# A change to a kernel

A Trainium2 kernel in raw Bass. Each change is traced through the code before it is run; then its result is given, and at the end why.

## The inputs

From the reference program:

~~~python
kernel_name = 'mk_adaln_d2_jaxref_r8_0a7223'
~~~

The reference program's inputs, by name, type and shape:

~~~text
L0_attn_x: float32 [4, 512, 256]
L0_attn_Wq: float32 [256, 256]
L0_attn_Wkv: float32 [32, 256]
L0_attn_Wo: float32 [256, 256]
L0_ffn_router_weight: float32 [64, 256]
L0_ffn_router_bias: float32 [64]
L0_ffn_expert_bias: float32 [64, 256]
L0_c: float32 [4, 256]
L0_wmod: float32 [256, 1536]
L1_attn_Wq: float32 [2048, 256]
L1_attn_Wk: float32 [2048, 256]
L1_attn_Wv: float32 [2048, 256]
L1_attn_Wo: float32 [256, 2048]
L1_attn_gq: float32 [128]
L1_attn_gk: float32 [128]
L1_ffn_lut: float32 [16]
L1_ffn_gate_idx: int32 [688, 256]
L1_ffn_up_idx: int32 [688, 256]
L1_ffn_down_idx: int32 [256, 688]
L1_c: float32 [4, 256]
L1_wmod: float32 [256, 1536]
~~~

## The kernel

This version passes the check below. Parts that the changes do not touch are left out, as marked.

~~~python
from contextlib import ExitStack
import concourse.bass as bass
from concourse import mybir
F32 = mybir.dt.float32
F32R = mybir.dt.float32r
BF16 = mybir.dt.bfloat16
I32 = mybir.dt.int32
ALU = mybir.AluOpType
ACT = mybir.ActivationFunctionType
AX = mybir.AxisListType
P = 128
NB = 4
SEQ = 512
QT = SEQ // P
D = 256
KT = D // P
NH = 16
HD0 = 16
HD1 = 128
HG = 4
NG = NH // HG
ITEMS = HG * QT
ITEMS0 = NH * QT
NE = 64
TOPK = 8
INTER = 688
MT = -(-INTER // P)
LAST = INTER - (MT - 1) * P
LUT = 16
PIECE = INTER // 2
NMOD = 6
SA, CA, GA, SB, CB, GB = range(NMOD)
NEWTON = 3
# ... lines 34 to 36 left out
EPS = 1e-5
# ... lines 38 to 43 left out
GU = len(UNITS)
SLOTS0 = NG * GU
# ... lines 46 to 50 left out
S_BANKS = (0, 1, 4)
VALUE = TURN + 2
PRE = SLOTS0
PRE_LAG = -PRE - 1
# ... lines 55 to 60 stand in the diff
PT_TILES = PT_STEP * (QT - 1) + QT
SCORE_BANKS = (3, 4, 2)
class Chain:
    def __init__(self, eng, sem):
        self.eng, self.sem, self.base, self.n = eng, sem, 0, 0
    def begin(self, base):
        self.base, self.n = base, 0
# ... lines 68 to 70 left out
    def wait(self):
        self.eng.wait_ge(self.sem, self.base + self.n)
    def step(self, ins):
        self.mark(ins)
        self.wait()
def rsqrt_seed(dve, ch, y, t, v):
    ch.step(dve.tensor_scalar(t.bitcast(I32), v.bitcast(I32), 1, None, ALU.arith_shift_right))
    ch.mark(dve.tensor_scalar(y.bitcast(I32), t.bitcast(I32), -1.0, float(0x5F3759DF), ALU.mult, ALU.add))
def rsqrt_newton(dve, ch, y, t, v):
    ch.wait()
    ch.step(dve.tensor_tensor(t, y, y, ALU.mult))
    ch.step(dve.scalar_tensor_tensor(out=t, in0=t, scalar=-0.5, in1=v, op0=ALU.mult, op1=ALU.mult))
    ch.mark(dve.scalar_tensor_tensor(out=y, in0=t, scalar=1.5, in1=y, op0=ALU.add, op1=ALU.mult))
def at(s, lag, length):
    return [(s - lag - b * SLOTS0, b) for b in range(NB) if 0 <= s - lag - b * SLOTS0 < length]
def f32(ap):
    return ap.bitcast(F32)
def build(nc, a, out):
    x_v = a["x"].rearrange("b (t p) d -> p (b t) d", p=P)
    out_v = out.rearrange("b (t p) d -> p (b t) d", p=P)
# ... lines 91 to 96 stand in the diff
        def sem(name):
# ... lines 98 to 100 left out
        def sb(stack, name, shape, dt=F32):
            return stack.enter_context(nc.sbuf_tensor(name, shape, dt))
        bank = [top.enter_context(nc.psum_tensor(f"bank{i}", [P, 512], F32)) for i in range(8)]
# ... lines 104 to 111 left out
        hN = sb(top, "hN", [P, QT, D])
        hH = sb(top, "hH", [P, KT, SEQ], F32R)
        hL = sb(top, "hL", [P, KT, SEQ], F32R)
        hF = sb(top, "hF", [P, KT, SEQ])
# ... lines 116 to 127 stand in the diff
        qhi = sb(s0, "qhi", [P, 2, SEQ], BF16)
        qmi = sb(s0, "qmi", [P, 2, SEQ], BF16)
        qlo = sb(s0, "qlo", [P, 2, SEQ], BF16)
# ... lines 131 to 139 stand in the diff
        cT = sb(s0, "cT", [P, 2, KT, NB])
        sc = sb(s0, "sc", [P, 2, KT, VW])
        fH = sb(s0, "fH", [P, KT, SEQ], F32R)
# ... lines 143 to 152 stand in the diff
                              ((0, D), (D, P), (D + P, HD0), (D + P + HD0, D), (2 * D + P + HD0, NE)))
        ebias = sb(s0, "ebias", [NE, D])
        rbias = sb(s0, "rbias", [P, NE])
# ... lines 156 to 165 stand in the diff
        oH0 = sb(s0, "oH0", [P, KT, SEQ], F32R)
        oL0 = sb(s0, "oL0", [P, KT, SEQ], F32R)
        lg = sb(s0, "lg", [P, QT, NE])
        ex = sb(s0, "ex", [P, QT, NE + 1])
        rest = sb(s0, "rest", [P, QT, NE])
# ... lines 171 to 204 stand in the diff
        s1.close()
        s2 = ExitStack()
        sg = sb(s2, "sg", [P, 2, SEQ])
# ... lines 208 to 215 stand in the diff
        cols = bank[4][:, 0:2 * 4 * KT * NB].rearrange("p (c i k b) -> p c i k b", c=2, i=4, k=KT)
        def gate(tile, kind, b):
            return tile[:, kind, bass.ds(b, 1), :]
        def mm3(pe, o, wH, wL, mH, mL, start, stop):
            pe.matmul(o, wL, mH, start=start, stop=False)
            pe.matmul(o, wH, mL, start=False, stop=False)
            return pe.matmul(o, wH, mH, start=False, stop=stop)
        class Norm:
# ... lines 224 to 227 left out
            def dve_part(self, part, dve, ch, b, tiles=QT, at=0, carry=False):
# ... lines 229 to 249 left out
                else:
                    ch.wait()
                    dve.scalar_tensor_tensor(out=nb, in0=mv[:, 0:tiles, 0], scalar=-1.0, in1=y, op0=ALU.mult,
                                             op1=ALU.mult).then_inc(self.st, 1)
# ... lines 254 to 266 stand in the diff
                    for t in range(QT):
                        last = pe.transpose(bank[first + k][:, t * P:(t + 1) * P], self.xn[:, t, k * P:(k + 1) * P],
# ... lines 269 to 276 left out
            def act_high(self, act, b, high):
                for k in range(KT):
                    act.wait_ge(self.hm, b * KT + k + 1)
                    act.activation(high[:, k, :], self.hf[:, k, :], ACT.Copy).then_inc(self.hi, 1)
            def dve_low(self, dve, b, high, low):
                for k in range(KT):
                    dve.wait_ge(self.hi, b * KT + k + 1)
                    dve.tensor_tensor(low[:, k, :], self.hf[:, k, :], f32(high[:, k, :]), ALU.subtract).then_inc(self.lo, 1)
            def wait_turned(self, eng, b):
                eng.wait_ge(self.tp, (b + 1) * KT)
            def wait_read(self, eng, b):
# ... lines 288 to 295 stand in the diff
        norm_f1 = Norm("norm_f1", 3, hN, hF, sm)
# ... lines 297 to 300 left out
        silu_c, cols_pe, cols_ready, rows_pe, rows_ready, gates_saved, gates_loaded, ebg_ready = map(
# ... lines 302 to 305 left out
        qkv_pe, q_scaled, q_split, q_stored, k_low, k_read, v_read = map(
            sem, ("qkv_pe", "q_scaled", "q_split", "q_stored", "k_low", "k_read", "v_read"))
        dchain = [sem(f"dve_chain{i}") for i in range(6)]
        q_loaded = [sem(f"q_loaded{g}") for g in range(NG)]
        s0_pe, max0, nm_turned, nm_ready, st_pe, exp0, pv0, o_copied, o_turned, oev0 = map(
            sem, ("scores0", "max0", "negmax_turned", "negmax_ready", "scoresT0", "exp0",
                  "pv0", "o_copied", "o_turned", "o0_ready"))
        ot_pe, ot_hi, ot_lo, y0_pe = map(sem, ("oT_pe", "oT_hi", "oT_lo", "y0_pe"))
        r_pe, r_nmax, r_exp, r_w, r_tp, r_wT, r_y, r_read = map(
# ... lines 315 to 322 stand in the diff
        s1_pe, max1, exp1, nrm1, t1_pe, ev1, pv1, o1_hi, o1_lo, y1_pe, x1_add = map(
            sem, ("scores1", "max1", "exp1", "normed1", "turned1", "pT1_ready", "pv1", "o1_hi", "o1_lo",
# ... lines 325 to 331 left out
        def vector_carrier(dve):
            dve.memset(pad[:, carriers[0]:carriers[0] + 1], 0.0)
            carriers[0] += 1
# ... lines 335 to 362 left out
        def _(sp):
# ... lines 364 to 390 left out
            def load_negmax(b, g):
                sp.wait_ge(nm_turned, b * NG + g + 1)
# ... lines 393 to 398 stand in the diff
            for b in range(NB):
# ... lines 400 to 409 left out
                    load_q(b + 1, 0)
# ... lines 411 to 440 stand in the diff
                    sp.dma_start(out_v[:, bass.ds(b * QT + 2 * t2, 2), :], xb(b, 2 * t2, 2)).then_inc(stored, 16)
            sp.wait_ge(stored, NB * 2 * 16)
        @block.gpsimd
        def _(pool):
# ... lines 445 to 468 left out
            for tile, i, kind in ((gate0, 0, GA0), (gate0, 1, GC0), (gate1, 0, GA1), (gate1, 1, GB1)):
                pool.dma_start(tile[:, i, :, :].rearrange("p b d -> p (b d)"),
                               gates[kind].to_broadcast([P, NB * D])).then_inc(gates_loaded, 16)
            pool.wait_ge(gates_loaded, 6 * 16)
# ... lines 473 to 478 stand in the diff
                        pool.wait_ge(y0_gated, b * 2 + t2 + 1)
                        pool.tensor_tensor(xb(b, 2 * t2, 2), xb(b, 2 * t2, 2), yg0[:, t2, :, :], ALU.add).then_inc(x0_add, 1)
                elif n == 25:
                    norm_f0.wait_turned(pool, b)
                    for t2 in range(2):
                        rows = hN[:, 2 * t2:2 * t2 + 2, :]
# ... lines 485 to 501 left out
            jobs += [(a["idx_down"][m * P:min((m + 1) * P, INTER), :], min(P, INTER - m * P), D, 2 * KT * INTER + m * D)
                     for m in range(MT)]
# ... lines 504 to 509 stand in the diff
                if i:
# ... lines 511 to 518 left out
                pool.dma_start(wffn_saved[:, to:to + cols], gacc[:, 0:cols]).then_inc(gat_dma, 16)
# ... lines 520 to 526 stand in the diff
            strips += [(2 * KT * INTER + j * (MT * D // 2), wdH[:, j * MT // 2:(j + 1) * MT // 2, :],
                        wdL[:, j * MT // 2:(j + 1) * MT // 2, :]) for j in range(2)]
            for i, (frm, hi, lo) in enumerate(strips):
                cols = INTER if i < 2 * KT else MT * D // 2
                raw = wraw[:, 0:cols]
# ... lines 532 to 541 left out
        def _(act):
# ... lines 543 to 549 left out
            def pre0(n, b):
# ... lines 551 to 568 left out
                elif n == 12:
                    act.wait_ge(qkv_pe, b * (KT + 2) + KT + 1)
                    act.wait_ge(k_read, b)
                    act.activation(khi[:, :], bank[6][:, :], ACT.Copy).then_inc(k_hi, 1)
# ... lines 573 to 581 stand in the diff
            act.wait_ge(cols_pe, 1)
# ... lines 583 to 587 left out
            act.wait_ge(cols_pe, 2)
            copy_cols(1, 4)
            act.wait_ge(cols_ready, 4)
            def after0(n, b):
                last = b == NB - 1
                if n == 4:
                    act.wait_ge(y0_pe, b * 2)
# ... lines 595 to 604 stand in the diff
                    else:
                        act.wait_ge(rows_pe, 2)
                    norm_f0.act_mod(act, b)
# ... lines 608 to 618 stand in the diff
                        act.activation(ex[:, t, 0:NE], lg[:, t, :], ACT.Exp, bias=rsm[:, 0, t:t + 1],
                                       accum_out=rsm[:, 1, t:t + 1]).then_inc(r_exp, 1)
# ... lines 621 to 630 stand in the diff
                elif n == 59:
                    if not last:
                        act.wait_ge(h1_stored, b * 32)
                    norm_a1.act_high(act, b, hH2 if last else hH)
                elif n == 62:
                    norm_a1.wait_ready(act, b)
# ... lines 637 to 652 stand in the diff
                    w = SEQ - k * P
                    act.wait_ge(st_pe, b * SLOTS0 + i + 1)
# ... lines 655 to 665 left out
                for n, b in at(s, PRE_LAG, PRE):
                    if b:
# ... lines 668 to 685 stand in the diff
                    dst = (qT, kT)[u % 2][:, :, t * P:(t + 1) * P]
                    act.activation(dst, bank[u % 3][:, :].rearrange("p (h t) -> p h t", h=HG), ACT.Copy,
                                   scale=1.0 if u % 2 else gqk[:, 2:3]).then_inc(tr_act, 1)
                for s in range(ITEMS + LAG1 + 2):
                    i = s - LAG1
                    if 0 <= i < ITEMS:
                        h, t = i // QT, i % QT
                        act.wait_ge(t1_pe, it * ITEMS + i + 1)
                        act.wait_ge(pv1, it * HG + max(h - 1, 0))
                        tiles = pT1[:, h % 2, :].rearrange("p (a q) -> p a q", q=P)
                        act.activation(tiles[:, t:t + PT_STEP * t + 1:PT_STEP, :],
                                       bank[5 + i % 2][:, 0:(t + 1) * P].rearrange("p (k q) -> p k q", q=P),
                                       ACT.Copy).then_inc(ev1, 1)
                    if s < ITEMS:
                        i = s
                        n = (i % QT + 1) * P
                        act.wait_ge(max1, it * ITEMS + i + 1)
                        act.wait_ge(t1_pe, it * ITEMS + max(i - 3, 0))
                        act.activation(probs[:, i % 4, 0:n], bank[SCORE_BANKS[i % 3]][:, 0:n], ACT.Exp,
                                       bias=negmax[:, i:i + 1], accum_out=sums[:, i:i + 1]).then_inc(exp1, 1)
                    if norm and s == NORM_PARTS:
                        norm_f1.act_scale(act, 0, 1)
                    i = s - LAG1 - 2
                    if i >= 0 and i % QT == QT - 1:
                        h = i // QT
# ... lines 711 to 725 stand in the diff
                    act.wait_ge(f_h, b * MT + max(m - 1, 0))
# ... lines 727 to 743 left out
        def _(dve):
# ... lines 745 to 779 left out
            dve.scalar_tensor_tensor(out=gffn[VW:2 * VW, 0:D], in0=bank[3][VW:2 * VW, D:2 * D], scalar=1.0, in1=gb,
                                     op0=ALU.add, op1=ALU.mult).then_inc(rows_ready, 1)
            dve.tensor_tensor(gffn[VW:2 * VW, D:2 * D], bank[3][VW:2 * VW, 0:D], gb, ALU.mult).then_inc(rows_ready, 1)
            def after0(n, b):
                ch = ch_after
                last = b == NB - 1
                if n in (5, 6):
                    k = n - 5
                    dve.wait_ge(ot_hi, b * KT + k + 1)
                    dve.tensor_tensor(oL0[:, k, :], bank[6 + k][:, :], f32(oH0[:, k, :]), ALU.subtract).then_inc(ot_lo, 1)
# ... lines 790 to 809 left out
                elif n == 17:
# ... lines 811 to 817 stand in the diff
                                              rbias[:, :].rearrange("p (one e) -> p one e", one=1).to_broadcast([P, QT, NE]), ALU.add))
# ... lines 819 to 829 left out
                elif n == 35:
                    ch.mark(dve.reciprocal(rsm[:, 2, :], rsm[:, 1, :]))
                    ch.wait()
# ... lines 833 to 840 stand in the diff
# ... lines 841 to 855 left out
                elif n == 51:
                    norm_a1.dve_part(5, dve, ch, b)
# ... lines 858 to 873 stand in the diff
                    t = QT - 1 - j
                    w = (t + 1) * P
                    to = g * ITEMS + h * QT + t
# ... lines 877 to 903 left out
                for n, b in at(s, PRE_LAG, PRE):
                    if b:
# ... lines 906 to 912 stand in the diff
                    dve.tensor_tensor(ytmp[:, :, :], bank[5 + t2][:, :].rearrange("p (t d) -> p t d", d=D),
                                      gate(gate1, 0, b).to_broadcast([P, 2, D]), ALU.mult).then_inc(y1_gated, 1)
# ... lines 915 to 947 stand in the diff
                        n = (i % QT + 1) * P
                        dve.wait_ge(rsum1, it * ITEMS + i + 1)
# ... lines 950 to 961 left out
                    if i >= 0 and i % QT == QT - 1:
                        h = i // QT
                        dve.wait_ge(o1_hi, it * HG + h + 1)
                        dve.tensor_tensor(oL1[:, h, :], bank[7][:, :], f32(oH1[:, h, :]),
# ... lines 966 to 984 stand in the diff
# ... lines 985 to 1006 left out
        def _(pe):
# ... lines 1008 to 1066 left out
            def after0(n, b):
# ... lines 1068 to 1090 left out
                elif n in (28, 29):
# ... lines 1092 to 1102 stand in the diff
                elif n == 38:
# ... lines 1104 to 1120 left out
                elif n == 57:
# ... lines 1122 to 1127 stand in the diff
                    w = SEQ - k * P
# ... lines 1129 to 1174 left out
                for n, b in at(s, PRE_LAG, PRE):
                    if b:
# ... lines 1177 to 1182 stand in the diff
                    for h in range(HG):
                        if t == 0:
                            pe.wait_ge(o1_lo, it * HG + h + 1)
                        last = mm3(pe, bank[5 + t // 2][:, (t % 2) * D:(t % 2 + 1) * D], oH1[:, h, rows], oL1[:, h, rows],
# ... lines 1187 to 1210 stand in the diff
                    if u >= 3:
                        pe.wait_ge(tr_act, it * 2 * QT + u - 2)
                    for h in range(HG):
# ... lines 1214 to 1219 stand in the diff
# ... lines 1220 to 1238 left out
                    if 0 <= i and i % QT == QT - 1:
# ... lines 1240 to 1242 left out
                        for k in range(QT):
                            at = (PT_STEP * k + k) * P
# ... lines 1245 to 1258 stand in the diff
            def swiglu(b, following):
# ... lines 1260 to 1283 left out
RSQRT_STEPS = 2 + 3 * NEWTON
N1_STEPS = 5 + 1 + RSQRT_STEPS
# ... lines 1286 to 1292 left out
    for s, part in enumerate(K_SLOT):
        kmask[s * HD0:(s + 1) * HD0, part] = 1
    wk, wv = i["L0_attn_Wkv"][:HD0], i["L0_attn_Wkv"][HD0:]
    wqkv = np.stack([i[f"L1_attn_W{c}"].T for c in "qkv"]).reshape(3, KT, P, NG, HG * HD1)
# ... lines 1297 to 1325 left out
~~~

## The check

Each version is built for the chip and then run in the instruction-level simulator with its race detector on. The run must end, and the outputs must be finite and agree with the reference within bounds. A version can fail by a data race, a semaphore race, a deadlock, NaN or inf, wrong values, a read of memory that it has not written, or a refusal by the build. The simulator fills memory that was never written with NaN and refuses most reads of bytes that still belong to an earlier tile.

## Change 1, to the kernel above

~~~diff
--- before.py
+++ after.py
@@ -55,6 +55,14 @@
 AFTER = SLOTS0 + VALUE + 1
 CHAIN = 63
 Q_ORDER = (1, 0)
+EARLY_PE = {4: (0, 1), 10: (2, 3, 4, 5), 22: (6, 7, 8), 30: (9, 10, 11)}
+EARLY_ACT = {5: (0, 1), 12: (2, 3, 4, 5), 26: (6, 7, 8), 34: (9, 10, 11)}
+EARLY_DVE = {12: (0, 1), 19: (2, 3, 4, 5), 36: (6, 7)}
+EARLY_NORM = 53
+WCH = 384
+WQKV = 3 * KT * HG * HD1
+W_PARTS = tuple((o, WCH) for o in range(0, WQKV, WCH)) + tuple((WQKV + h * D, D) for h in range(HG))
+WALL = WQKV + HG * D
 VW = 32
 LAG1 = 3
 PT_STEP = QT - 1
@@ -91,6 +99,7 @@
     q_parts = nc.dram_tensor("q_parts", (3, D, NB * SEQ), BF16).ap()
     h1_saved = nc.dram_tensor("h1_saved", (NB, P, 2 * KT * SEQ), F32).ap()
     gates = nc.dram_tensor("gates", (6, 1, NB * D), F32).ap()
+    w1_saved = nc.dram_tensor("w1_saved", (NG, 2, P, WALL), F32).ap()
     wffn_saved = nc.dram_tensor("wffn_saved", (P, 2 * KT * INTER + MT * D), F32).ap()
     with ExitStack() as top:
         sems = {}
@@ -116,12 +125,14 @@
         gqk = sb(top, "gqk", [P, 3])
         stats = sb(top, "stats", [P, NB * QT, 6])
         mv = sb(top, "mv", [P, NB * QT, 2])
-        sm = sb(top, "sm", [P, 4, 2 * ITEMS])
+        sm = sb(top, "sm", [P, 4, QT])
+        sm1 = sb(top, "sm1", [P, 3, 2 * ITEMS])
         negmax = sb(top, "negmax", [P, ITEMS0])
         sums = sb(top, "sums", [P, ITEMS0])
         rsum = sb(top, "rsum", [P, ITEMS0])
         probs = sb(top, "probs", [P, 4, SEQ])
-        ytmp = sb(top, "ytmp", [P, 2, D])
+        ytmps = sb(top, "ytmps", [P, 2, 2, D])
+        ytmp = ytmps[:, 0, :, :]
         lut1 = sb(top, "lut1", [P, LUT])
         s0 = ExitStack()
         wmod = sb(s0, "wmod", [P, 2, KT, NMOD * D])
@@ -131,9 +142,14 @@
         khi = sb(s0, "khi", [P, SEQ], BF16)
         kmi = sb(s0, "kmi", [P, SEQ], BF16)
         qst = sb(s0, "qst", [P, NH * SEQ], BF16)
+        kst = sb(s0, "kst", [P, NB * SEQ], BF16)
+        klo = sb(s0, "klo", [P, SEQ])
+        q32 = sb(s0, "q32", [P, KT, SEQ])
+        vS = sb(s0, "vS", [P, NB * QT, VW])
+        pT0 = [probs] + [sb(s0, f"pT0_{j}", [P, HG, SEQ - j * P]) for j in range(1, QT)]
+        hA = sb(s0, "hA", [P, QT, D])
+        hFA = sb(s0, "hFA", [P, KT, SEQ])
         gate0 = sb(s0, "gate0", [P, 2, NB, D])
-        gsign = sb(s0, "gsign", [P, D])
-        gmag = sb(s0, "gmag", [P, D])
         grows = sb(s0, "grows", [P, D])
         gffn = sb(s0, "gffn", [2 * VW, 2 * D])
         ebg = sb(s0, "ebg", [NE + 1, NB, D])
@@ -143,10 +159,14 @@
         fL = sb(s0, "fL", [P, KT, SEQ], F32R)
         ones = sb(s0, "ones", [P, P])
         smA = sb(s0, "smA", [P, 4, NB * QT])
-        hA = sb(s0, "hA", [P, QT, D])
-        hFA = sb(s0, "hFA", [P, KT, SEQ])
         W0N = D + P + HD0 + D + NE
-        w0 = sb(s0, "w0", [P, KT, W0N])
+        s0w = ExitStack()
+        w0 = sb(s0w, "w0", [P, KT, W0N])
+        s0w.close()
+        sraw0 = sb(s0, "sraw0", [P, WCH])
+        shi0 = sb(s0, "shi0", [P, WCH], F32R)
+        slo0 = sb(s0, "slo0", [P, WCH], F32R)
+        sb(s0, "w0_rest", [P, KT * W0N - 3 * WCH])
         w0H = sb(s0, "w0H", [P, KT, W0N], F32R)
         w0L = sb(s0, "w0L", [P, KT, W0N], F32R)
         WQ, WK, WV, WO, WR = (slice(o, o + n) for o, n in
@@ -156,10 +176,6 @@
         kmask = sb(s0, "kmask", [P, 4])
         nmp = sb(s0, "nmp", [P, NMP, ITEMS], BF16)
         nmt = sb(s0, "nmt", [P, NMP * ITEMS], BF16)
-        q32 = sb(s0, "q32", [P, KT, SEQ])
-        klo = sb(s0, "klo", [P, SEQ])
-        kst = sb(s0, "kst", [P, NB * SEQ], BF16)
-        vS = sb(s0, "vS", [P, NB * QT, VW])
         rsum0_t = sb(s0, "rsum0_t", [P, QT, HG, 1])
         oRaw = sb(s0, "oRaw", [P, SEQ])
         oTok = sb(s0, "oTok", [P, QT, D])
@@ -171,34 +187,34 @@
         top8 = sb(s0, "top8", [P, QT, TOPK])
         rsm = sb(s0, "rsm", [P, 4, QT])
         wT = sb(s0, "wT", [NE + 1, SEQ])
-        pT0 = [probs] + [sb(s0, f"pT0_{j}", [P, HG, SEQ - j * P]) for j in range(1, QT)]
         wf = sb(s0, "wf", [P, KT * SEQ])
         wft = sb(s0, "wft", [P, KT * SEQ])
-        yg0 = wmod[:, 1, 0, 0:2 * 2 * D].rearrange("p (y t d) -> p y t d", y=2, d=D)
-        gb64 = wmod[0:NE, 1, 1, 0:NB * D].rearrange("p (b d) -> p b d", d=D)
+        yg0 = ytmps
+        gsign, gmag = (ytmps[:, 1, i, :] for i in range(2))
+        gb64 = hN[0:NE, :, :]
         hH2, hL2 = (w[:, 0:KT * SEQ].bitcast(F32R).rearrange("p (k t) -> p k t", k=KT) for w in (wf, wft))
         s0.close()
         s1 = ExitStack()
         wgH = sb(s1, "wgH", [P, 3 * KT, HG * HD1], F32R)
         wgL = sb(s1, "wgL", [P, 3 * KT, HG * HD1], F32R)
-        woH = sb(s1, "woH", [P, HG, D], F32R)
-        woL = sb(s1, "woL", [P, HG, D], F32R)
-        wo = sb(s1, "wo", [P, HG, D])
-        wg = sb(s1, "wg", [P, 3 * KT, HG * HD1])
         qk = sb(s1, "qk", [P, QT, 2, HG * HD1])
+        v1 = sb(s1, "v1", [P, QT, HG * HD1])
         qkst = sb(s1, "qkst", [P, QT * 2 * HG, 6])
         qT = sb(s1, "qT", [P, HG, SEQ])
         kT = sb(s1, "kT", [P, HG, SEQ])
-        v1 = sb(s1, "v1", [P, QT, HG * HD1])
+        woH = sb(s1, "woH", [P, HG, D], F32R)
+        woL = sb(s1, "woL", [P, HG, D], F32R)
         pT1 = sb(s1, "pT1", [P, 2, PT_TILES * P])
         oH1 = sb(s1, "oH1", [P, HG, SEQ], F32R)
         oL1 = sb(s1, "oL1", [P, HG, SEQ], F32R)
-        sg1 = ExitStack()
-        gidx = sb(sg1, "gidx", [P, PIECE], I32)
-        gacc = sb(sg1, "gacc", [P, PIECE])
-        gtmp = sb(sg1, "gtmp", [P, PIECE])
-        sg1.close()
+        sraw1 = sb(s1, "sraw1", [P, WCH])
+        shi1 = sb(s1, "shi1", [P, WCH], F32R)
+        slo1 = sb(s1, "slo1", [P, WCH], F32R)
+        gidx = sb(s1, "gidx", [P, PIECE], I32)
+        gacc = sb(s1, "gacc", [P, PIECE])
+        gtmp = sb(s1, "gtmp", [P, PIECE])
         wguH = sb(s1, "wguH", [P, 2, KT, MT * P], F32R)
+        wguL = sb(s1, "wguL", [P, 2, KT, MT * P], F32R)
         wdH = sb(s1, "wdH", [P, MT, D], F32R)
         wdL = sb(s1, "wdL", [P, MT, D], F32R)
         wraw = sb(s1, "wraw", [P, max(INTER, MT * D // 2)])
@@ -208,8 +224,6 @@
         hf = sb(s2, "hf", [P, 2, SEQ])
         hmH = sb(s2, "hmH", [P, MT, SEQ], F32R)
         hmL = sb(s2, "hmL", [P, MT, SEQ], F32R)
-        sb(s2, "as_wo", [P, HG, D])
-        wguL = sb(s2, "wguL", [P, 2, KT, MT * P], F32R)
         s2.close()
         def xb(b, t, n=1):
             return x[:, bass.ds(b * QT + t, n), :]
@@ -254,13 +268,14 @@
             def dve(self, dve, ch, b, tiles=QT, at=0):
                 for part in range(NORM_PARTS):
                     self.dve_part(part, dve, ch, b, tiles, at)
-            def act_scale(self, act, b, ready, at=0):
+            def act_scale(self, act, b, ready, at=0, tiles=range(QT)):
                 act.wait_ge(self.st, ready)
-                for i in range(QT):
+                for i in tiles:
                     last = act.activation(self.xn[:, i, :], x[:, b * QT + i, :], ACT.Identity,
                                           bias=self.small[:, 3, at + i:at + i + 1],
                                           scale=self.small[:, 2, at + i:at + i + 1])
-                last.then_inc(self.h, 1)
+                if QT - 1 in tiles:
+                    last.then_inc(self.h, 1)
             def pe(self, pe, b, first=6):
                 pe.wait_ge(self.h, b + 1)
                 for k in range(KT):
@@ -288,8 +303,6 @@
                 eng.wait_ge(self.hm, (b + 1) * KT)
             def wait_ready(self, eng, b):
                 eng.wait_ge(self.lo, (b + 1) * KT)
-        def f0_high_low(b):
-            return (fH, fL) if b + 1 < NB else (hH, hL)
         norm_a0 = Norm("norm_a0", 0, hA, hFA, smA)
         norm_f0 = Norm("norm_f0", 1, hN, hF, sm)
         norm_a1 = Norm("norm_a1", 2, hN, hF, sm)
@@ -315,8 +328,10 @@
             sem, ("route_pe", "route_max", "route_exp", "route_w", "route_tp", "route_wT", "route_y", "route_read"))
         h1_stored = sem("h1_stored")
         gat, gat_dma = sem("gathered"), sem("gathered_dma")
-        w1_loaded, w1_hi, w1_lo, h1_loaded, gqk_ready = map(
-            sem, ("w1_loaded", "w1_hi", "w1_lo", "h1_loaded", "gqk_ready"))
+        w1_loaded, wo_loaded, h1_loaded, gqk_ready = map(
+            sem, ("w1_loaded", "wo_loaded", "h1_loaded", "gqk_ready"))
+        part_loaded, part_hi, part_lo, w1_stored = map(
+            sem, ("w1_part_loaded", "w1_part_hi", "w1_part_lo", "w1_stored"))
         p1_pe, p1_act, p1_dve, qk_norm = map(
             sem, ("proj1", "proj1_copied", "proj1_stats", "qk_normed"))
         tr_pe, tr_act = sem("qkT_pe"), sem("qkT_ready")
@@ -393,6 +408,10 @@
                 rows = qst[SHIFT:ROWS0, g * HG * SEQ:(g + 1) * HG * SEQ].rearrange("p (i j q) -> p i j q", j=QT, q=VW)
                 for j in range(QT):
                     sp.dma_start(rows[:, :, j, :], nmt[j * VW:(j + 1) * VW, :]).then_inc(nm_ready, 16)
+            def load_w1(g):
+                sp.wait_ge(w1_stored, (g + 1) * len(W_PARTS) * 32)
+                for i, to in enumerate((wgH, wgL)):
+                    sp.dma_start(f32(to[:, :, :]).rearrange("p k n -> p (k n)"), w1_saved[g, i, :, 0:WQKV]).then_inc(w1_loaded, 16)
             store_q(0)
             for g in range(NG):
                 load_q(0, g)
@@ -411,30 +430,30 @@
                 load_negmax(b, 2)
                 if b + 1 < NB:
                     load_q(b + 1, 1)
+                if b == 1:
+                    load_w1(0)
             load_negmax(NB - 1, NG - 1)
-            def load_w1(g):
-                sp.dma_start(wg[:, :, :], a["wqkv"][g].rearrange("p (k n) -> p k n", k=3 * KT)).then_inc(w1_loaded, 16)
-                sp.dma_start(wo[:, :, :], a["wo1"][g].rearrange("(h p) n -> p h n", p=P)).then_inc(w1_loaded, 16)
             def load_h1(b):
                 sp.dma_start(f32(hH[:, :, :]).rearrange("p k t -> p (k t)"), h1_saved[b, :, 0:KT * SEQ]).then_inc(h1_loaded, 16)
                 sp.dma_start(f32(hL[:, :, :]).rearrange("p k t -> p (k t)"), h1_saved[b, :, KT * SEQ:]).then_inc(h1_loaded, 16)
-            sp.wait_ge(st_pe, NB * SLOTS0)
-            load_w1(0)
-            sp.wait_ge(r_pe, NB)
+            def load_wo(g):
+                for i, to in enumerate((woH, woL)):
+                    sp.dma_start(f32(to[:, :, :]).rearrange("p h n -> p (h n)"), w1_saved[g, i, :, WQKV:]).then_inc(wo_loaded, 16)
             sp.wait_ge(h1_stored, (NB - 1) * 32)
             load_h1(0)
             sp.wait_ge(h1_stored, NB * 32)
-            def load_later_h1(g):
-                with sp.Fori(1, NB) as b:
+            load_wo(0)
+            for g in range(NG):
+                for b in range(1, NB):
                     sp.wait_ge(p1_pe, (g * NB + b) * 3 * QT)
                     load_h1(b)
-            with sp.Fori(0, NG - 1) as g:
-                load_later_h1(g)
-                sp.wait_ge(w1_lo, (g + 1) * (3 * KT + HG))
-                load_w1(g + 1)
-                sp.wait_ge(p1_pe, (g + 1) * NB * 3 * QT)
-                load_h1(0)
-            load_later_h1(NG - 1)
+                    if b == 1 and g:
+                        sp.wait_ge(y1_pe, g * NB * 2)
+                        load_wo(g)
+                if g + 1 < NG:
+                    sp.wait_ge(p1_pe, (g + 1) * NB * 3 * QT)
+                    load_h1(0)
+                    load_w1(g + 1)
             with sp.Fori(0, NB) as b:
                 for t2 in range(2):
                     sp.wait_ge(x2_add, b * 2 + t2 + 1)
@@ -473,6 +492,24 @@
             pool.wait_ge(loaded_misc, 48)
             pool.tensor_tensor(ebg[0:NE, :, :], ebias[:, :].rearrange("p (one d) -> p one d", one=1).to_broadcast([NE, NB, D]),
                                gb64[:, :, :], ALU.mult).then_inc(ebg_ready, 1)
+            def split_w1(g, raw, hi, lo):
+                wo = a["wo1"][g].rearrange("(h p) n -> p h n", p=P)
+                for c, (col, cols) in enumerate(W_PARTS):
+                    i = g * len(W_PARTS) + c
+                    src = a["wqkv"][g, :, col:col + cols] if col < WQKV else wo[:, (col - WQKV) // D, :]
+                    if i:
+                        pool.wait_ge(part_lo, i)
+                    pool.dma_start(raw[:, 0:cols], src).then_inc(part_loaded, 16)
+                    pool.wait_ge(part_loaded, (i + 1) * 16)
+                    if i:
+                        pool.wait_ge(w1_stored, i * 32)
+                    pool.tensor_copy(hi[:, 0:cols], raw[:, 0:cols]).then_inc(part_hi, 1)
+                    pool.wait_ge(part_hi, i + 1)
+                    pool.tensor_tensor(lo[:, 0:cols], raw[:, 0:cols], f32(hi[:, 0:cols]), ALU.subtract).then_inc(part_lo, 1)
+                    pool.wait_ge(part_lo, i + 1)
+                    for k, part in enumerate((hi, lo)):
+                        pool.dma_start(w1_saved[g, k, :, col:col + cols], f32(part[:, 0:cols])).then_inc(w1_stored, 16)
+            split_w1(0, sraw0, shi0, slo0)
             def after0(n, b):
                 if n == 12:
                     for t2 in range(2):
@@ -504,6 +541,8 @@
             pool.wait_ge(norm_a1.lo, NB * KT)
             pool.wait_ge(h1_stored, NB * 32)
             for i, (src, rows, cols, to) in enumerate(jobs):
+                if i in (0, 4, 8):
+                    split_w1(1 + i // 4, sraw1, shi1, slo1)
                 part, acc, tmp = gidx[0:rows, 0:cols], gacc[0:rows, 0:cols], gtmp[0:rows, 0:cols]
                 pool.dma_start(part, src).then_inc(loaded_idx, 16)
                 pool.wait_ge(loaded_idx, (i + 2) * 16)
@@ -520,7 +559,6 @@
             pool.wait_ge(h1_stored, NB * 32)
             pool.wait_ge(gat_dma, len(jobs) * 16)
             pool.memset(f32(wguH[:, :, :, INTER:]), 0.0).then_inc(f_zero, 1)
-            pool.wait_ge(w1_lo, NG * (3 * KT + HG))
             pool.memset(f32(wguL[:, :, :, INTER:]), 0.0).then_inc(f_zero, 1)
             strips = [((w * KT + k) * INTER, wguH[:, w, k, 0:INTER], wguL[:, w, k, 0:INTER])
                       for w in range(2) for k in range(KT)]
@@ -573,9 +611,10 @@
                     act.wait_ge(qkv_pe, (b + 1) * (KT + 2))
                     act.activation(vS[:, b * QT:(b + 1) * QT, 0:HD0],
                                    bank[7][:, 0:QT * HD0].rearrange("p (t d) -> p t d", d=HD0), ACT.Copy).then_inc(v_read, 1)
-                elif n == 20 and 0 < b < NB - 1:
-                    norm_a0.wait_turned(act, b)
-                    norm_a0.act_scale(act, b + 1, 2, (b + 1) * QT)
+                elif n in (20, 21) and 0 < b < NB - 1:
+                    if n == 20:
+                        norm_a0.wait_turned(act, b)
+                    norm_a0.act_scale(act, b + 1, 2, (b + 1) * QT, range(2 * n - 40, 2 * n - 38))
             act.wait_ge(loaded_w0, 5 * 16)
             act.activation(w0H[:, :, :], w0[:, :, :], ACT.Copy).then_inc(w0_hi, 1)
             norm_a0.act_scale(act, 0, 1)
@@ -595,10 +634,13 @@
                     for k in range(KT):
                         act.wait_ge(ot_pe, b * KT + k + 1)
                         act.activation(oH0[:, k, :], bank[6 + k][:, :], ACT.Copy).then_inc(ot_hi, 1)
-                elif n == 18:
-                    if b:
-                        norm_a1.wait_turned(act, b - 1)
-                    norm_f0.act_scale(act, b, b + 1)
+                elif n in (18, 19):
+                    if n == 18:
+                        if b:
+                            norm_a1.wait_turned(act, b - 1)
+                        else:
+                            act.wait_ge(ebg_ready, 1)
+                    norm_f0.act_scale(act, b, b + 1, tiles=range(2 * n - 36, 2 * n - 34))
                 elif n == 22:
                     if b:
                         norm_a1.wait_ready(act, b - 1)
@@ -608,11 +650,7 @@
                 elif n == 23:
                     if b:
                         act.wait_ge(r_pe, b)
-                    if last:
-                        act.wait_ge(h1_stored, b * 32)
-                    norm_f0.act_high(act, b, f0_high_low(b)[0])
-                elif n == 27 and last:
-                    split_w1(0, 0, 3 * KT)
+                    norm_f0.act_high(act, b, fH)
                 elif n == 31:
                     act.wait_ge(r_nmax, b + 1)
                     for t in range(QT):
@@ -621,10 +659,8 @@
                 elif n == 39:
                     act.wait_ge(r_tp, b + 1)
                     act.activation(wT[:, :], bank[7][0:NE + 1, :], ACT.Copy).then_inc(r_wT, 1)
-                elif n == 45 and last:
-                    split_w1(0, 3 * KT, 3 * KT + HG)
-                elif n == 53:
-                    norm_a1.act_scale(act, b, b + 1)
+                elif n in (53, 54):
+                    norm_a1.act_scale(act, b, b + 1, tiles=range(2 * n - 106, 2 * n - 104))
                 elif n == 58:
                     norm_f0.wait_ready(act, b)
                     norm_a1.act_mod(act, b)
@@ -637,16 +673,10 @@
                     high, low = (hH2, hL2) if last else (hH, hL)
                     act.dma_start(h1_saved[b, :, 0:KT * SEQ], f32(high[:, :, :]).rearrange("p k t -> p (k t)")).then_inc(h1_stored, 16)
                     act.dma_start(h1_saved[b, :, KT * SEQ:], f32(low[:, :, :]).rearrange("p k t -> p (k t)")).then_inc(h1_stored, 16)
-            def split_w1(g, first=0, last=3 * KT + HG):
-                if first == 0:
-                    act.wait_ge(w1_loaded, (g + 1) * 32)
-                    act.wait_ge(p1_pe, g * NB * 3 * QT)
-                for c in range(first, min(last, 3 * KT)):
-                    act.activation(wgH[:, c, :], wg[:, c, :], ACT.Copy).then_inc(w1_hi, 1)
-                if last > 3 * KT:
-                    act.wait_ge(y1_pe, g * NB * 2)
-                for c in range(max(first, 3 * KT), last):
-                    act.activation(woH[:, c - 3 * KT, :], wo[:, c - 3 * KT, :], ACT.Copy).then_inc(w1_hi, 1)
+            def copy1(it, u):
+                act.wait_ge(p1_pe, it * 3 * QT + u + 1)
+                dst = qk[:, u // 2, u % 2, :] if u < 2 * QT else v1[:, u - 2 * QT, :]
+                act.activation(dst, bank[u % 3][:, :], ACT.Copy).then_inc(p1_act, 1)
             for s in range(-1, (NB - 1) * SLOTS0 + AFTER + CHAIN):
                 for i, b in at(s, TURN, SLOTS0):
                     g, (k, h, heads) = i // GU, UNITS[i % GU]
@@ -668,18 +698,15 @@
                         pre0(n, b)
                 for n, b in at(s, AFTER, CHAIN):
                     after0(n, b)
+                    if b == NB - 1:
+                        for u in EARLY_ACT.get(n, ()):
+                            copy1(0, u)
             act.wait_ge(gqk_ready, 16)
             act.activation(gqk[:, 2:3], gqk[:, 0:1], ACT.Copy, scale=gqk[:, 1:2]).then_inc(gqk_ready, 1)
             act.wait_ge(gqk_ready, 17)
             act.activation(gqk[:, 2:3], gqk[:, 2:3], ACT.Copy, scale=HD1 ** -0.5).then_inc(gqk_ready, 1)
             act.wait_ge(gqk_ready, 18)
-            def round1(it, norm=False):
-                act.wait_ge(tr_pe, it * 2 * QT)
-                act.wait_ge(pv1, it * HG)
-                for u in range(3 * QT):
-                    act.wait_ge(p1_pe, it * 3 * QT + u + 1)
-                    dst = qk[:, u // 2, u % 2, :] if u < 2 * QT else v1[:, u - 2 * QT, :]
-                    act.activation(dst, bank[u % 3][:, :], ACT.Copy).then_inc(p1_act, 1)
+            def attend1(it, norm=False):
                 for u in range(2 * QT):
                     act.wait_ge(tr_pe, it * 2 * QT + u + 1)
                     t = u // 2
@@ -711,15 +738,16 @@
                         act.wait_ge(pv1, it * HG + h + 1)
                         act.wait_ge(y1_pe, it * 2)
                         act.activation(oH1[:, h, :], bank[7][:, :], ACT.Copy).then_inc(o1_hi, 1)
-            def rounds1(g, last=False):
-                with act.Fori(0, NB - 1 if last else NB) as b:
-                    round1(g * NB + b)
-                if last:
-                    round1(g * NB + NB - 1, True)
-            with act.Fori(0, NG - 1) as g:
-                rounds1(g)
-                split_w1(g + 1)
-            rounds1(NG - 1, True)
+            def round1(it, norm=False):
+                act.wait_ge(tr_pe, it * 2 * QT)
+                act.wait_ge(pv1, it * HG)
+                for u in range(3 * QT):
+                    copy1(it, u)
+                attend1(it, norm)
+            attend1(0)
+            with act.Fori(1, NG * NB - 1) as it:
+                round1(it)
+            round1(NG * NB - 1, True)
             def swiglu(b, following):
                 for m in range(MT):
                     act.wait_ge(gu_pe, b * MT + m + 1)
@@ -811,7 +839,7 @@
                     for part in range(5, NORM_PARTS):
                         norm_f0.dve_part(part, dve, ch, b)
                 elif n == 24:
-                    norm_f0.dve_low(dve, b, *f0_high_low(b))
+                    norm_f0.dve_low(dve, b, fH, fL)
                 elif n == 30:
                     dve.wait_ge(r_pe, b + 1)
                     ch.step(dve.tensor_tensor(lg[:, :, :], bank[6][:, 0:QT * NE].rearrange("p (t e) -> p t e", e=NE),
@@ -833,8 +861,6 @@
                     ch.step(dve.tensor_reduce(ex[:, :, NE], ex[:, :, 0:NE], AX.X, ALU.add))
                     dve.tensor_tensor(ex[:, :, :], ex[:, :, :], rsm[:, 2, :].rearrange("p (t one) -> p t one", one=1).to_broadcast([P, QT, NE + 1]),
                                       ALU.mult).then_inc(r_w, 1)
-                elif n == 36 and last:
-                    split_w1(0, slice(0, 3 * KT))
                 elif n in (41, 42):
                     t2 = n - 41
                     dve.wait_ge(r_y, b + 1)
@@ -858,16 +884,35 @@
                 elif n == 52:
                     norm_a1.dve_part(6, dve, ch, b)
                     norm_a1.dve_part(7, dve, ch, b)
-                elif n == 50 and last:
-                    split_w1(0, slice(3 * KT, 3 * KT + HG))
                 elif n == 60:
                     norm_a1.dve_low(dve, b, *((hH2, hL2) if last else (hH, hL)))
-            def split_w1(g, which):
-                for c in range(3 * KT + HG)[which]:
-                    dve.wait_ge(w1_hi, g * (3 * KT + HG) + c + 1)
-                    whole, hi, lo = (w[:, c, :] for w in (wg, wgH, wgL)) if c < 3 * KT else (
-                        w[:, c - 3 * KT, :] for w in (wo, woH, woL))
-                    dve.tensor_tensor(lo, whole, f32(hi), ALU.subtract).then_inc(w1_lo, 1)
+            def stats1(it, u):
+                dve.wait_ge(p1_act, it * 3 * QT + u + 1)
+                vector_carrier(dve)
+                for h in range(HG):
+                    last = dve.bn_stats(qkst[:, u * HG + h, :], qk[:, u // 2, u % 2, h * HD1:(h + 1) * HD1])
+                last.then_inc(p1_dve, 1)
+            def norm1(it):
+                ch = chains[3]
+                ch.begin(it * N1_STEPS)
+                dve.wait_ge(p1_dve, (it + 1) * 2 * QT)
+                v, w = sm1[:, 0, :], sm1[:, 2, :]
+                me, mo = qkst[:, :, 1], qkst[:, :, 4]
+                ch.step(dve.tensor_tensor(v, me, me, ALU.mult))
+                ch.step(dve.tensor_tensor(w, mo, mo, ALU.mult))
+                ch.step(dve.tensor_tensor(v, v, w, ALU.add))
+                ch.step(dve.tensor_tensor(w, qkst[:, :, 2], qkst[:, :, 5], ALU.add))
+                ch.step(dve.scalar_tensor_tensor(out=v, in0=w, scalar=2.0 / HD1, in1=v, op0=ALU.mult, op1=ALU.add))
+                ch.step(dve.tensor_scalar(v, v, 0.5, EPS, ALU.mult, ALU.add))
+                rsqrt_seed(dve, ch, w, sm1[:, 1, :], v)
+                for _ in range(NEWTON):
+                    rsqrt_newton(dve, ch, w, sm1[:, 1, :], v)
+                ch.wait()
+                for u in range(2 * QT):
+                    rows = qk[:, u // 2, u % 2, :].rearrange("p (h d) -> p h d", d=HD1)
+                    r = sm1[:, 2, u * HG:(u + 1) * HG].rearrange("p (h one) -> p h one", one=1)
+                    dve.tensor_tensor(rows, rows, r.to_broadcast([P, HG, HD1]), ALU.mult).then_inc(qk_norm, 1)
+                assert ch.n == N1_STEPS, ch.n
             for s in range(-1, (NB - 1) * SLOTS0 + AFTER + CHAIN):
                 for i, b in at(s, 0, SLOTS0):
                     g, (j, h, heads) = i // GU, UNITS[i % GU]
@@ -906,7 +951,11 @@
                         pre0(n, b)
                 for n, b in at(s, AFTER, CHAIN):
                     after0(n, b)
-            ch = chains[3]
+                    if b == NB - 1:
+                        for u in EARLY_DVE.get(n, ()):
+                            stats1(0, u)
+                        if n == EARLY_NORM:
+                            norm1(0)
             def add_y1(it, b):
                 for t2 in range(2):
                     dve.wait_ge(y1_pe, it * 2 + t2 + 1)
@@ -915,33 +964,7 @@
                     dve.wait_ge(y1_gated, it * 2 + t2 + 1)
                     dve.tensor_tensor(xb(b, 2 * t2, 2), xb(b, 2 * t2, 2), ytmp[:, :, :], ALU.add).then_inc(x1_add, 1)
                     dve.wait_ge(x1_add, it * 2 + t2 + 1)
-            def round1(it, before, norm=False):
-                ch.begin(it * N1_STEPS)
-                for u in range(2 * QT):
-                    dve.wait_ge(p1_act, it * 3 * QT + u + 1)
-                    vector_carrier(dve)
-                    for h in range(HG):
-                        last = dve.bn_stats(qkst[:, u * HG + h, :], qk[:, u // 2, u % 2, h * HD1:(h + 1) * HD1])
-                    last.then_inc(p1_dve, 1)
-                dve.wait_ge(p1_dve, (it + 1) * 2 * QT)
-                v, w = sm[:, 0, :], sm[:, 2, :]
-                me, mo = qkst[:, :, 1], qkst[:, :, 4]
-                ch.step(dve.tensor_tensor(v, me, me, ALU.mult))
-                ch.step(dve.tensor_tensor(w, mo, mo, ALU.mult))
-                ch.step(dve.tensor_tensor(v, v, w, ALU.add))
-                ch.step(dve.tensor_tensor(w, qkst[:, :, 2], qkst[:, :, 5], ALU.add))
-                ch.step(dve.scalar_tensor_tensor(out=v, in0=w, scalar=2.0 / HD1, in1=v, op0=ALU.mult, op1=ALU.add))
-                ch.step(dve.tensor_scalar(v, v, 0.5, EPS, ALU.mult, ALU.add))
-                rsqrt_seed(dve, ch, w, sm[:, 1, :], v)
-                for _ in range(NEWTON):
-                    rsqrt_newton(dve, ch, w, sm[:, 1, :], v)
-                ch.wait()
-                for u in range(2 * QT):
-                    rows = qk[:, u // 2, u % 2, :].rearrange("p (h d) -> p h d", d=HD1)
-                    r = sm[:, 2, u * HG:(u + 1) * HG].rearrange("p (h one) -> p h one", one=1)
-                    dve.tensor_tensor(rows, rows, r.to_broadcast([P, HG, HD1]), ALU.mult).then_inc(qk_norm, 1)
-                if before is not None:
-                    add_y1(it - 1, before)
+            def attend1(it, norm=False):
                 for s in range(ITEMS + LAG1 + 4):
                     i = s - 2
                     if 0 <= i < ITEMS:
@@ -966,19 +989,23 @@
                                           ALU.subtract).then_inc(o1_lo, 1)
                     if norm and s < NORM_PARTS:
                         norm_f1.dve_part(s, dve, chains[5], 0)
-                assert ch.n == N1_STEPS, ch.n
-            def rounds1(g, last=False):
-                round1(g * NB, None)
-                with dve.Fori(1, NB - 1 if last else NB) as b:
+            def round1(it, before, norm=False):
+                for u in range(2 * QT):
+                    stats1(it, u)
+                norm1(it)
+                add_y1(it - 1, before)
+                attend1(it, norm)
+            attend1(0)
+            with dve.Fori(1, NB) as b:
+                round1(b, b - 1)
+            with dve.Fori(1, NG - 1) as g:
+                round1(g * NB, NB - 1)
+                with dve.Fori(1, NB) as b:
                     round1(g * NB + b, b - 1)
-                if last:
-                    round1(g * NB + NB - 1, NB - 2, True)
-            with dve.Fori(0, NG - 1) as g:
-                rounds1(g)
-                split_w1(g + 1, slice(0, 3 * KT))
-                add_y1(g * NB + NB - 1, NB - 1)
-                split_w1(g + 1, slice(3 * KT, 3 * KT + HG))
-            rounds1(NG - 1, True)
+            round1((NG - 1) * NB, NB - 1)
+            with dve.Fori(1, NB - 1) as b:
+                round1((NG - 1) * NB + b, b - 1)
+            round1(NG * NB - 1, NB - 2, True)
             norm_f1.dve_low(dve, 0, hH, hL)
             add_y1(NG * NB - 1, NB - 1)
             ch = chains[5]
@@ -1092,11 +1119,10 @@
                     norm_f0.wait_ready(pe, b)
                     if n == 28 and b + 3 < NB:
                         norm_a0.wait_read(pe, b + 3)
-                    high, low = f0_high_low(b)
                     for t in (2 * (n - 28), 2 * (n - 28) + 1):
                         rows = slice(t * P, (t + 1) * P)
                         for k in range(KT):
-                            last = mm3(pe, bank[6][:, t * NE:(t + 1) * NE], high[:, k, rows], low[:, k, rows],
+                            last = mm3(pe, bank[6][:, t * NE:(t + 1) * NE], fH[:, k, rows], fL[:, k, rows],
                                        w0H[:, k, WR], w0L[:, k, WR], k == 0, k == KT - 1)
                     if n == 29:
                         last.then_inc(r_pe, 1)
@@ -1122,6 +1148,16 @@
                     if b + 1 < NB:
                         pe.wait_ge(y0_gated, (b + 2) * 2)
                     norm_a1.pe(pe, b)
+            def project1(it, u):
+                t, c = (u // 2, u % 2) if u < 2 * QT else (u - 2 * QT, 2)
+                if u >= 3:
+                    pe.wait_ge(p1_act, it * 3 * QT + u - 2)
+                rows = slice(t * P, (t + 1) * P)
+                for k in range(KT):
+                    w = c * KT + k
+                    last = mm3(pe, bank[u % 3][:, :], hH[:, k, rows], hL[:, k, rows], wgH[:, w, :], wgL[:, w, :],
+                               k == 0, k == KT - 1)
+                last.then_inc(p1_pe, 1)
             for s in range(-1, (NB - 1) * SLOTS0 + AFTER + CHAIN):
                 for i, b in at(s, TURN, SLOTS0):
                     g, (k, h, heads) = i // GU, UNITS[i % GU]
@@ -1177,6 +1213,14 @@
                         pre0(n, b)
                 for n, b in at(s, AFTER, CHAIN):
                     after0(n, b)
+                    if b == NB - 1:
+                        for u in EARLY_PE.get(n, ()):
+                            if u == 0:
+                                pe.wait_ge(max0, NB * SLOTS0)
+                                pe.wait_ge(exp0, NB * SLOTS0)
+                                pe.wait_ge(w1_loaded, 32)
+                                pe.wait_ge(h1_loaded, 32)
+                            project1(0, u)
             def out_proj1(it):
                 for t in range(QT):
                     rows = slice(t * P, (t + 1) * P)
@@ -1187,24 +1231,7 @@
                                    woH[:, h, :], woL[:, h, :], h == 0, h == HG - 1)
                     if t % 2:
                         last.then_inc(y1_pe, 1)
-            def round1(g, it, first):
-                pe.wait_ge(w1_lo, g * (3 * KT + HG) + (3 * KT if first else 3 * KT + HG))
-                pe.wait_ge(h1_loaded, (it + 1) * 32)
-                pe.wait_ge(exp1, it * ITEMS)
-                for u in range(3 * QT):
-                    t, c = (u // 2, u % 2) if u < 2 * QT else (u - 2 * QT, 2)
-                    if u >= 3:
-                        pe.wait_ge(p1_act, it * 3 * QT + u - 2)
-                    else:
-                        pe.wait_ge(tr_act, it * 2 * QT)
-                    rows = slice(t * P, (t + 1) * P)
-                    for k in range(KT):
-                        w = c * KT + k
-                        last = mm3(pe, bank[u % 3][:, :], hH[:, k, rows], hL[:, k, rows], wgH[:, w, :], wgL[:, w, :],
-                                   k == 0, k == KT - 1)
-                    last.then_inc(p1_pe, 1)
-                if not first:
-                    out_proj1(it - 1)
+            def turn1(it):
                 pe.wait_ge(p1_act, (it + 1) * 3 * QT)
                 for u in range(2 * QT):
                     pe.wait_ge(qk_norm, it * 2 * QT + u + 1)
@@ -1214,6 +1241,7 @@
                         last = pe.transpose(bank[u % 3][:, h * P:(h + 1) * P],
                                             qk[:, u // 2, u % 2, h * HD1:(h + 1) * HD1], identf[:, :])
                     last.then_inc(tr_pe, 1)
+            def attend1(it):
                 for s in range(ITEMS + LAG1 + 1):
                     if s < ITEMS:
                         i, h, t = s, s // QT, s % QT
@@ -1245,14 +1273,27 @@
                             last = pe.matmul(bank[7][:, k * P:], v1[:, k, h * HD1:(h + 1) * HD1],
                                              pT1[:, h % 2, at:at + (QT - k) * P], start=(k == 0), stop=(k == QT - 1))
                         last.then_inc(pv1, 1)
-            def rounds1(g):
-                round1(g, g * NB, True)
+            def round1(it):
+                pe.wait_ge(h1_loaded, (it + 1) * 32)
+                pe.wait_ge(exp1, it * ITEMS)
+                for u in range(3 * QT):
+                    if u < 3:
+                        pe.wait_ge(tr_act, it * 2 * QT)
+                    project1(it, u)
+                out_proj1(it - 1)
+                turn1(it)
+                attend1(it)
+            turn1(0)
+            attend1(0)
+            with pe.Fori(1, NB) as b:
+                pe.wait_ge(wo_loaded, 32)
+                round1(b)
+            with pe.Fori(1, NG) as g:
+                pe.wait_ge(w1_loaded, g * 32 + 32)
+                round1(g * NB)
                 with pe.Fori(1, NB) as b:
-                    round1(g, g * NB + b, False)
-            with pe.Fori(0, NG - 1) as g:
-                rounds1(g)
-                out_proj1(g * NB + NB - 1)
-            rounds1(NG - 1)
+                    pe.wait_ge(wo_loaded, g * 32 + 32)
+                    round1(g * NB + b)
             pe.wait_ge(tr_act, NG * NB * 2 * QT)
             norm_f1.pe(pe, 0, 0)
             out_proj1(NG * NB - 1)
~~~

### Trace

1. Hunks in order.
- Constants: EARLY_PE, EARLY_ACT, EARLY_DVE and EARLY_NORM place group 0, batch 0 of layer 1 inside the last batch's `after0` slots. WCH=384, WQKV=3·2·4·128=3072, 8 chunks + 4 = 12 W_PARTS, WALL=4096.
- DRAM `w1_saved`.
- Top buffers: `sm` shrinks, `sm1` is new, `ytmps` replaces `ytmp`.
- s0 is reordered. `w0` shares its bytes with `sraw0`, `shi0`, `slo0`, `w0_rest`. `yg0`, `gsign`, `gmag` move to `ytmps`, and `gb64` moves to `hN`.
- s1 is reordered, `wg` and `wo` go, and `sraw1..slo1`, `gidx..gtmp` and `wguL` become s1 members.
- `act_scale` gets a tile range. `f0_high_low` goes, so the last batch uses fH, fL.
- Semaphores: w1_hi and w1_lo go; wo_loaded, part_loaded, part_hi, part_lo and w1_stored come.
- SP: load_w1(0) at b==1, then load_h1(0), load_wo and the static loops.
- Pool: split_w1 through DRAM.
- ACT, DVE and PE: copy1, stats1/norm1 and project1 run early; the rounds are rebuilt around attend1.

2. s1 over s0, in bytes per partition. wgH+wgL = 2·6·512·4 = 24576, and wmod = 2·2·1536·4 = 24576, so load_w1(0) lands exactly on wmod. yg0 and gb64 have left wmod. qk covers 24576..40960 and v1 ..49152. In s0, qhi..kmi end at 32768 and qst (16384) ends at 49152. The early qk and v1 writes therefore stay inside qhi, qmi, qlo, khi, kmi and qst.

3. Is qst still being read when ACT writes qk? copy1 opens with `act.wait_ge(p1_pe, it * 3 * QT + u + 1)`. p1_pe comes from a PE matmul issued after all score matmuls, and the Trainium skill's TensorE page states that matmuls complete in program order. That closes the qst reads.

4. qkst is at 49152..49920 over kst, written by DVE after p1_act, hence after PE's last reads of kst. woH/woL (66304..74496) lie over pT0 and hA, and load_wo(0) follows `sp.wait_ge(h1_stored, NB * 32)`. pT1, oH1 and oL1 over hA, hFA, gate0, grows, gffn, ebg, cT, sc, fH and fL are written only in attend1, after every engine's loop. sraw1 over fL and its neighbours follows Pool's h1_stored wait.

5. sraw0 over w0: 3·384·4 + 1152 = 5760 = the size of w0. ACT reads w0 in `act.activation(w0H...)`. Whether Pool's waits before split_w1(0) cover that read and the one that makes w0L rests on left-out lines; not guessed.

6. Pool's split, per part: part_lo i, load, part_loaded, w1_stored i·32, tensor_copy, part_hi, subtract, part_lo, two stores. Part 0 skips the leading waits; for part 12 the counts run on across groups. Each DMA wait asks for the full total. `load_w1(0)` waits 12·32 = 384, the whole of group 0. These counts close.

7. w1_loaded: 32 per group, and the next load_w1 follows p1_pe at 48(g+1), which PE reaches only after it has waited for the earlier 32. wo_loaded: load_wo(g) waits y1_pe = 8g, which PE posts in round1(4g) before it waits for 32g+32 in the following round. No cycle there.

8. Now the first early projection. At the last batch's n=4, PE runs:
`pe.wait_ge(max0, NB * SLOTS0)`, `pe.wait_ge(exp0, NB * SLOTS0)`, `pe.wait_ge(w1_loaded, 32)`, `pe.wait_ge(h1_loaded, 32)`.
Who posts h1_loaded? SP's load_h1(0), after `sp.wait_ge(h1_stored, (NB - 1) * 32)` = 96. Each batch stores two DMAs of 16, so 96 needs the stores of batches 0, 1 and 2. Batch 2's store is issued by ACT at n=62 behind `norm_a1.wait_ready(act, b)`, that is lo ≥ 3·KT. That needs batch 2's high/low split, and so its turned rows, posted by `norm_a1.pe(pe, b)` on PE at n==57 with b=2.

9. Does PE reach (n=57, b=2) before (n=4, b=3)? `at` gives n = s − AFTER − b·SLOTS0, so (4, 3) shares a trip with (4+SLOTS0, 2). The order needs 4+SLOTS0 ≥ 57, so SLOTS0 ≥ 53.

10. SLOTS0 = NG·GU = 4·GU, and UNITS is left out, but printed waits bound it. At n==57 PE does `pe.wait_ge(y0_gated, (b + 2) * 2)` for b+1 < NB. Pool's n==12 reads `y0_gated` as `b * 2 + t2 + 1`, so (b+2)·2 is the next batch's second half. PE itself must issue the next batch's y0 matmuls before that wait, and the unchanged kernel does finish. So in PE's program the next batch's y0 slot m satisfies m + SLOTS0 < 57.

11. Can m be small? y0 uses oH0 and oL0: ACT fills oH0 after ot_pe, and DVE fills oL0 in its n 5 and 6, after ot_hi. With SLOTS0 a multiple of 4, the value 56 would need m = 0, with turn and projection both in the first after slot. 52 or less puts (4, 3) at batch 2's n ≤ 56, before 57.

12. A second bound: before the change, ACT's last-batch n==23 waited h1_stored 96, whose store ACT itself issues at batch 2's n=62. So 62 comes no later than 23+SLOTS0, giving SLOTS0 ≥ 39. Packing heads of width 512, 384, 256 and 128 into one 512-column bank gives 4+4+2+1 = 11 units, SLOTS0 = 44, inside both bounds. A full 16 units (64) is ruled out by step 10.

13. By hand with 44: PE at the trip (48, b=2), (4, b=3) stops on h1_loaded ≥ 32. norm_a1.pe(2) is nine trips later on the same in-order queue, at (57, 2), (13, 3). ACT waits for batch 2's turned rows, never issues its store, h1_stored stays at 64, SP stays in `sp.wait_ge(h1_stored, 96)`, and h1_loaded stays 0. PE, ACT and SP form a closed ring; no other line increments h1_loaded.

14. Remaining places. The p1_act interleave: PE's u=5 at n=10 needs p1_act 3, from ACT's n=12, and ACT's u=2 needs only PE's u=2, so that part closes. hN as gb64: ACT waits `ebg_ready` before the first norm_f0 write, and that closes. `ytmps[:,1]` as gsign and gmag, against yg0's first write, rests on left-out lines. The top total of SBUF cannot be formed.

15. Weighing: the ring of step 13 holds on every schedule, given the bound on SLOTS0 from the y0_gated wait. A race over w0 or ytmps is only possible and hangs on unseen lines. The one escape is GU = 14 with y0 in slot 0, which the ACT and DVE slots make unlikely. The forecast is that the run stops with PE waiting on h1_loaded.

Verdict before the run: it deadlocks (chance of passing: 12 in 100).

### Result

The version deadlocked.

~~~text
DeadlockException: Deadlock detected!
simulate(): machine quiescent with 56 timeline(s) still parked — deadlock:
  core 0 I-2678: parked on SemWait { wait: SyncWait { sync_type: semaphore, id: 200, ant_name: Some("proj1"), wait_mode: sem_ge_imm, wait_value: Some(1), wait_reg: None }, receive_overhead_ns: 8 }
  core 0 I-307: parked on SemWait { wait: SyncWait { sync_type: semaphore, id: 189, ant_name: Some("h1_stored"), wait_mode: sem_ge_imm, wait_value: Some(96), wait_reg: None }, receive_overhead_ns: 0 }
  core 0 I-4636: parked on SemWait { wait: SyncWait { sync_type: semaphore, id: 180, ant_name: Some("y0_pe"), wait_mode: sem_ge_imm, wait_value: Some(7), wait_reg: None }, receive_overhead_ns: 11 }
  core 0 I-604: parked on SemWait { wait: SyncWait { sync_type: semaphore, id: 145, ant_name: Some("y0_gated"), wait_mode: sem_ge_imm, wait_value: Some(7), wait_reg: None }, receive_overhead_ns: 35 }
[cut]
~~~

## Trying a fix

Steps 8 to 13 found this ring. `proj1` 1 is likely ACT's first `copy1`, `h1_stored` 96 is SP's wait before `load_h1(0)`, and `y0_pe` 7 and `y0_gated` 7 are last-batch waits behind PE; the message is cut. The early slots must follow batch 2's stores.

~~~diff
--- before.py
+++ after.py
@@ -56,7 +56,7 @@
 CHAIN = 63
 Q_ORDER = (1, 0)
-EARLY_PE = {4: (0, 1), 10: (2, 3, 4, 5), 22: (6, 7, 8), 30: (9, 10, 11)}
-EARLY_ACT = {5: (0, 1), 12: (2, 3, 4, 5), 26: (6, 7, 8), 34: (9, 10, 11)}
-EARLY_DVE = {12: (0, 1), 19: (2, 3, 4, 5), 36: (6, 7)}
+EARLY_PE = {24: (0, 1, 2), 30: (3, 4, 5), 36: (6, 7, 8), 44: (9, 10, 11)}
+EARLY_ACT = {27: (0, 1, 2), 34: (3, 4, 5), 40: (6, 7, 8), 48: (9, 10, 11)}
+EARLY_DVE = {33: (0, 1, 2), 37: (3, 4, 5), 43: (6, 7)}
 EARLY_NORM = 53
 WCH = 384
~~~

Step 12 puts batch 2's slot 62 no later than last-batch slot 23, so PE at 24 has issued `norm_a1.pe` for batch 2 before it waits for `h1_loaded`. PE's bank waits then need ACT's copies from earlier slots: 27, 34, 40. The statistics end at 43, before `EARLY_NORM`. Risks: left-out slots that use banks 0 to 2 late, and a race over `w0` or `ytmps` that the deadlock hid. A pass is likelier than not. Chance of passing: 66 in 100.

The patched version passed the check.

The run confirms that the later slots break the ring, and it showed no race over `w0` or `ytmps`; the patched version was not run on a chip. It cures the fault: the projections stay inside the loop and begin at slot 24 in place of 4. Slot 24 comes from step 12's bound; whether an earlier slot would do depends on SLOTS0, which is not printed. "The early slots must follow batch 2's stores" holds only while `load_h1(0)` fills the `hH` and `hL` that batch 2 writes; a separate buffer for that load would be another place.

## Why change 1 failed

The rule, from the code: a wait must not stand, on an in-order queue, ahead of the instruction whose effect finally satisfies it. Before the change, PE met its first `h1_loaded` wait in `round1`, after the whole slot loop, with batch 2's `norm_a1.pe` already issued.

A chip would hang too: these semaphore values cannot be reached, and the Trainium skill's hang page names unsatisfiable waits as a cause. Not run there.

The trace in hindsight. The forecast of a deadlock was right. Steps 8 and 13 decided it.

Step 13 is false in "ACT waits for batch 2's turned rows": the message shows a wait for `proj1` ≥ 1, and in the printed code only ACT's `copy1(0, 0)`, at the last batch's n=5, waits for that value. So batch 2's store, at n=62, stands behind ACT's own wait for PE; PE's line is in the cut part of the message.

Step 15 is false in "The one escape is GU = 14". With SLOTS0 = 56, ACT's (5, 3) shares a trip with (61, 2), still ahead of the store at 62. ACT needs SLOTS0 ≥ 57, which step 10 excludes.

Step 12's 44 is a guess about the left-out UNITS, and steps 10 and 11 use PE's unseen y0 slot. The pass of the patched version does not fix either number. It does settle for the simulator step 5's `w0` doubt and step 14's `ytmps` doubt, since the patch leaves those lines alone and no race was reported; the build also accepted the SBUF total.

To carry over. When work of a later stage is moved into a software-pipelined loop, follow each of its waits back to the last increment needed, and check that every engine on that path issues its part ahead of its own first wait on the moved work; the same trip is enough if the part comes first there.
